# A change to a kernel

A Trainium2 kernel in raw Bass. Each change is traced through the code before it is run; then its result is given, and at the end why.

## The inputs

The reference program's inputs, by name, type and shape:

~~~text
L0_attn_x: float32 [32, 256, 128]
L0_attn_W_in: float32 [128, 256]
L0_attn_b_in: float32 [256]
L0_attn_basis_real: float32 [256, 8]
L0_attn_basis_imag: float32 [256, 8]
L0_attn_ln_w: float32 [16]
L0_attn_ln_b: float32 [16]
L0_attn_theta: float32 [8]
L0_attn_omega: float32 [8]
L0_attn_sigma: float32 [8]
L0_attn_W_sp: float32 [8, 256]
L0_attn_b_sp: float32 [256]
L0_attn_W_g: float32 [256, 256]
L0_attn_b_g: float32 [256]
L0_attn_W_out: float32 [256, 128]
L0_attn_b_out: float32 [128]
L0_attn_norm_w: float32 [128]
L0_attn_norm_b: float32 [128]
L0_ffn_Wq: float32 [128, 128]
L0_ffn_Wk: float32 [128, 128]
L0_ffn_Wv: float32 [128, 128]
L0_ffn_Wo: float32 [128, 128]
L0_ffn_g1: float32 [128]
L0_ffn_b1: float32 [128]
L0_ffn_g2: float32 [128]
L0_ffn_b2: float32 [128]
L0_ffn_Wg: float32 [128, 8]
L0_ffn_W1: float32 [8, 128, 64]
L0_ffn_W2: float32 [8, 64, 128]
~~~

## The kernel

This version passes the check below. Parts that the changes do not touch are left out, as marked.

~~~python
from contextlib import ExitStack
import concourse.bass as bass
from concourse import mybir
F32 = mybir.dt.float32
BF16 = mybir.dt.bfloat16
U32 = mybir.dt.uint32
ALU = mybir.AluOpType
ACT = mybir.ActivationFunctionType
AX_X = mybir.AxisListType.X
EPS = 1e-5
P = 128
HEADS = 16
GROUP = 4
GROUPS = HEADS // GROUP
ORDER = [8 * u + 2 * j + o for u in range(HEADS // 8) for o in range(2) for j in range(GROUP)]
SPAN = 16
TERMS = ((0, 0), (0, 1), (1, 0), (0, 2), (2, 0), (1, 1))
PART_ROW = 32
SHIFT_ROW = PART_ROW + 8 * len(TERMS)
STACK_ROWS = SHIFT_ROW + 2
UNROLL = 4
WEIGH_AT = (7, 10, 12)
P_RING = 8
GATE_COLS = 96
class Batch:
    def __init__(self, turn, offset):
        self.turn, self.offset = turn, offset
    def ago(self, n):
        return Batch(self.turn, self.offset - n)
    def past(self, n):
        return self.turn is not None or self.offset >= n
    def turnof(self, n):
        return self.offset % n
    def index(self):
        return self.offset if self.turn is None else self.turn * UNROLL + self.offset
class Count:
    def __init__(self, sem, per, every=1):
        self.sem, self.per, self.every = sem, per, every
    def at(self, b, n=None):
        value = self.per * (b.offset // self.every) + (self.per if n is None else n)
        assert value > 0
        if b.turn is None:
            return value
        return b.turn * (self.per * (UNROLL // self.every)) + value
def build(nc, x, W_in, b_in, W_sp_bias, W_g, b_g, W_out, b_out, norm_w, norm_b,
          Wq, Wk, Wv, Wo, g1, b1, g2, b2, Wgate, W1, W2, out):
    B, T, D = x.shape
    TT = T // P
    DIN = W_in.shape[1]
    FB = DIN // P
    DK = D // HEADS
    E, _, EH = W1.shape
    HB = E * EH // P
    EPB = P // EH
    N = T
    assert D == P and TT == 2 and DIN == 2 * P and DK == 8 and EPB == 2 and E == 8
    SCALE = float(DK) ** -0.5
    with ExitStack() as ctx:
        def sb(name, shape, dt=F32):
            return ctx.enter_context(nc.sbuf_tensor(name, shape, dt))
        def bank(name):
            return ctx.enter_context(nc.psum_tensor(name, [P, 512], F32))
        def sem(name):
            return ctx.enter_context(nc.semaphore(name))
        def count(name, per, every=1):
            if every == 1:
                return Count(sem(name), per)
            return [Count(sem(f"{name}{k}"), per, every) for k in range(every)]
# ... lines 69 to 71 left out
        w_in = sb("w_in", [P, DIN])
        w_inT = sb("w_inT", [P, FB, P])
        w_g = sb("w_g", [P, FB, DIN])
        b_in_c = sb("b_in_c", [P, FB])
        b_g_c = sb("b_g_c", [P, FB])
        b_sp_c = sb("b_sp_c", [P, FB])
# ... lines 78 to 110 left out
        L = sb("L", [P, 2, TT, D])
        Lb = sb("Lb", [P, TT, D])
        xb = sb("xb", [P, 2, TT, D])
        LT = sb("LT", [P, N])
        th = sb("th", [P, FB, N])
        sg = sb("sg", [P, FB, N])
# ... lines 117 to 138 left out
        k_stack = [sb(f"k_stack{k}", [STACK_ROWS, HEADS, N], BF16) for k in range(4)]
# ... lines 140 to 167 left out
        mix_wide = sb("mix_wide", [P, HB, N])
        hid = sb("hid", [P, 2, HB, N])
        hidw = sb("hidw", [P, HB, N])
        ob = sb("ob", [P, TT, D])
        mix_dram = nc.dram_tensor("mix_dram", [E, N], F32, kind="Internal").ap()
        bank_s = [bank(f"bank_s{k}") for k in range(2)]
        bank_m = [bank(f"bank_m{k}") for k in range(2)]
        bank_o = bank("bank_o")
        bank_a = bank("bank_a")
        bank_c = bank("bank_c")
        bank_d = bank("bank_d")
        carrier = sem("carrier")
        s_load_mix = sem("s_load_mix")
        s_load = sem("s_load")
        s_const = sem("s_const")
        s_zero = sem("s_zero")
        s_set = sem("s_set")
        s_copied = sem("s_copied")
        s_fold_v = sem("s_fold_v")
        s_fold_p = sem("s_fold_p")
        x_in = count("x_in", 16, 2)
        st1 = count("st1", TT)
        mv1_ok = count("mv1_ok", TT)
        ve1_ok = count("ve1_ok", 1)
        rstd1_ok = count("rstd1_ok", 1)
        L_ok = count("L_ok", TT)
        Lb_ok = count("Lb_ok", 1)
        xb_ok = count("xb_ok", 1)
        LT_up = count("LT_up", 1)
        LT_ok = count("LT_ok", 1)
        z_up = count("z_up", 1)
        th_ok = count("th_ok", FB)
        sg_ok = count("sg_ok", 1)
        gT_ok = count("gT_ok", FB)
        o_up = count("o_up", 1)
        r_ok = count("r_ok", 1)
        st2 = count("st2", TT)
        mv2_ok = count("mv2_ok", TT)
        ve2_ok = count("ve2_ok", 1)
        rstd2_ok = count("rstd2_ok", 1)
        a_ok = count("a_ok", TT)
        x1_ok = count("x1_ok", 2)
        st3 = count("st3", TT)
        mv3_ok = count("mv3_ok", TT)
        ve3_ok = count("ve3_ok", 2)
# ... lines 213 to 226 left out
        low_ok = count("low_ok", 1)
        stacked = count("stacked", 16 * 2 * len(TERMS), 2)
        m_up = count("m_up", HEADS)
        m_ok = count("m_ok", HEADS)
# ... lines 231 to 276 left out
        TURNS = (B - 4 - LOOP0) // UNROLL
        AFTER = LOOP0 + UNROLL * TURNS
        LAST = B + 3
        def slots(eng, slot):
            def batches(s, turn=None):
                def at(ahead):
                    b = s + ahead
                    return Batch(turn, b) if turn is not None or 0 <= b < B else None
                return at
            for s in range(FIRST, LOOP0):
                slot(batches(s))
            with eng.Fori(0, TURNS) as turn:
                for u in range(UNROLL):
                    slot(batches(LOOP0 + u, turn))
            for s in range(AFTER, LAST):
                slot(batches(s))
        def carry(eng, b):
            if b.turn is not None:
                eng.sem_inc(carrier, 1)
        def v_places(k):
            two = v_one[:, k, :, :, :].rearrange("p t h c -> p (t h c)").rearrange("p (u q c) -> p u q c", q=4, c=SPAN)
            return two[:, :, 0:4:3, :]
        block = ctx.enter_context(nc.Block())
        @block.sync
        def _(eng):
            def row(v):
                return v.rearrange("(o n) -> o n", o=1).broadcast_to([P, v.shape[0]])
            def cols(v):
                return v.rearrange("(c p) -> p c", p=P)
            def slot(at):
# ... lines 307 to 355 left out
            def store(b):
                eng.wait_ge(ob_ok.sem, ob_ok.at(b))
                carry(eng, b)
                eng.dma_start(out[b.index(), :, :].rearrange("(t p) d -> p t d", p=P), ob[:, :, :])\
                   .then_inc(o_out.sem, 16)
            def load_x(b):
                k = b.turnof(2)
                if b.past(2):
                    eng.wait_ge(xb_ok.sem, xb_ok.at(b.ago(2)))
                    carry(eng, b)
                    eng.wait_ge(L_ok.sem, L_ok.at(b.ago(2)))
                    carry(eng, b)
                eng.dma_start(xin[:, k, :, :], x[b.index(), :, :].rearrange("(t p) d -> p t d", p=P))\
                   .then_inc(x_in[k].sem, 16)
            def stack_up(b, part):
                for t, pair in enumerate(TERMS):
                    for which, stack in enumerate((q_stack[b.turnof(4)], k_stack[b.turnof(4)])):
                        if pair[which] == part:
                            row = PART_ROW + DK * t
                            eng.dma_start(stack[row:row + DK, :, :], parts[:, part, which, :])\
                               .then_inc(stacked[b.turnof(2)].sem, 16)
            def shift(b, half):
                k4, k2 = b.turnof(4), b.turnof(2)
                eng.wait_ge(mlo_ok.sem, mlo_ok.at(b, half + 1))
                carry(eng, b)
                eng.wait_ge(mhi_ok.sem, mhi_ok.at(b, half + 1))
                carry(eng, b)
                if b.past(4):
                    eng.wait_ge(s_up.sem, s_up.at(b.ago(4)))
                    carry(eng, b)
                hs = slice(half * (HEADS // 2), (half + 1) * (HEADS // 2))
                eng.dma_start(q_stack[k4][SHIFT_ROW:SHIFT_ROW + 1, hs, :], max_hi[:, half, :])\
                   .then_inc(shift_in[half][k2].sem, 16)
                eng.dma_start(q_stack[k4][SHIFT_ROW + 1:SHIFT_ROW + 2, hs, :], max_lo[:, half, :])\
                   .then_inc(shift_in[half][k2].sem, 16)
            mix_loads = [
                (w_in[:, :], W_in), (w_g[:, :, :], W_g.rearrange("(j p) n -> p j n", p=P)),
                (b_in_c[:, :], cols(b_in)), (b_g_c[:, :], cols(b_g)), (b_sp_c[:, :], cols(W_sp_bias)),
                (w_out[:, :, :], W_out.rearrange("(j p) n -> p j n", p=P)),
                (b_out_r[:, :], row(b_out)), (norm_w_r[:, :], row(norm_w)), (norm_b_r[:, :], row(norm_b)),
            ]
            loads = [
                (w_qkv[:, 0, :], Wq), (w_qkv[:, 1, :], Wk), (w_qkv[:, 2, :], Wv), (w_o[:, :], Wo),
                (g1_c[:, :], cols(g1)), (b1_c[:, :], cols(b1)), (g2_c[:, :], cols(g2)), (b2_c[:, :], cols(b2)),
                (w_gate[:, :], Wgate), (w_1[:, :, :], W1.rearrange("e d h -> d e h")),
                (w_2[:, :, :], W2.rearrange("(j o) h d -> (o h) j d", o=EPB)),
            ]
            assert (len(mix_loads), len(loads)) == (MIX_LOADS, LOADS)
            load_x(Batch(None, 0))
            for to, of in mix_loads:
                eng.dma_start(to, of, allow_slow_non_contiguous=True).then_inc(s_load_mix, 16)
            for to, of in loads:
                eng.dma_start(to, of, allow_slow_non_contiguous=True).then_inc(s_load, 16)
            eng.wait_ge(s_set, 2)
            copies = 0
            for stack in k_stack + q_stack[1:]:
                eng.dma_start(stack[0:PART_ROW, :, :], q_stack[0][0:PART_ROW, :, :]).then_inc(s_copied, 16)
                copies += 1
            for stack in k_stack[1:]:
                eng.dma_start(stack[SHIFT_ROW:STACK_ROWS, :, :], k_stack[0][SHIFT_ROW:STACK_ROWS, :, :])\
                   .then_inc(s_copied, 16)
                copies += 1
# ... lines 418 to 421 left out
        def _(eng):
# ... lines 423 to 428 left out
            eng.iota(iota_e[:, :], pattern=[[1, E]], base=0, channel_multiplier=0,
                     allow_small_or_imprecise_dtypes=True).then_inc(s_const, 1)
            eng.wait_ge(s_const, 4)
            eng.memset(v_one[:, :, :, :, :], 0.0).then_inc(s_zero, 1)
# ... lines 433 to 436 left out
            assert SET_POOL == 6
            eng.wait_ge(s_load_mix, 16 * MIX_LOADS)
            def wide(v):
                return v[:, :].rearrange("p (o d) -> p o d", o=1).broadcast_to([P, TT, D])
            def slot(at):
                b = at(3)
                if b:
# ... lines 444 to 451 left out
                    for t in range(TT):
                        eng.tensor_scalar(a[:, t, :], r[:, b.turnof(2), t, :], mv2[:, t, 0:1], rstd2[:, t:t + 1],
                                          ALU.subtract, ALU.mult).then_inc(a_ok.sem, 1)
                b = at(4)
                if b:
# ... lines 457 to 477 left out
                if b:
                    k = b.turnof(2)
                    eng.wait_ge(a_ok.sem, a_ok.at(b))
                    if b.past(1):
                        eng.wait_ge(x1_ok.sem, x1_ok.at(b.ago(1)))
                    eng.tensor_tensor(aw[:, :, :], a[:, :, :], wide(norm_w_r), ALU.mult).then_inc(x1_ok.sem, 1)
                    eng.wait_ge(x1_ok.sem, x1_ok.at(b, 1))
                    eng.wait_ge(xb_ok.sem, xb_ok.at(b))
                    if b.past(2):
                        eng.wait_ge(kept.sem, kept.at(b.ago(2)))
                        eng.wait_ge(L3_ok.sem, L3_ok.at(b.ago(2)))
                        eng.wait_ge(n3_ok.sem, n3_ok.at(b.ago(2)))
                    eng.tensor_tensor(x1[:, k, :, :], aw[:, :, :], xb[:, k, :, :], ALU.add)\
                       .then_inc(x1_ok.sem, 1)
                b = at(4)
                if b:
                    k = b.turnof(2)
                    eng.wait_ge(L_ok.sem, L_ok.at(b))
                    if b.past(1):
                        eng.wait_ge(r_ok.sem, r_ok.at(b.ago(1)))
                    eng.tensor_tensor(Lb[:, :, :], L[:, k, :, :], wide(b_out_r), ALU.add)\
                       .then_inc(Lb_ok.sem, 1)
                b = at(2)
                if b:
                    eng.wait_ge(mid_ok.sem, mid_ok.at(b))
                    if b.past(1):
                        eng.wait_ge(stacked[b.ago(1).turnof(2)].sem, stacked[b.ago(1).turnof(2)].at(b.ago(1)))
                    eng.tensor_tensor(parts[:, 2, :, :], rest[:, :, :], parts[:, 1, :, :], ALU.subtract)\
                       .then_inc(low_ok.sem, 1)
                b = at(4)
                if b:
                    eng.wait_ge(th_ok.sem, th_ok.at(b))
                    if b.past(1):
                        eng.wait_ge(gT_ok.sem, gT_ok.at(b.ago(1)))
                    carry(eng, b)
                    eng.tensor_scalar(sg[:, :, :], th[:, :, :], 0.5, 0.5, ALU.mult, ALU.add)\
                       .then_inc(sg_ok.sem, 1)
                b = at(3)
                if b:
                    k = b.turnof(2)
                    eng.wait_ge(ve3_ok.sem, ve3_ok.at(b))
                    if b.past(2):
                        eng.wait_ge(n3_ok.sem, n3_ok.at(b.ago(2)))
                        eng.wait_ge(L3_ok.sem, L3_ok.at(b.ago(2)))
                    eng.tensor_tensor(rstd3[:, k, :, :].rearrange("p k t -> p (k t)"),
                                      ve3[:, :, :].rearrange("p k t -> p (k t)"), minus_half[:, 0:2 * TT],
                                      ALU.pow).then_inc(rstd3_ok.sem, 1)
                b = at(-3)
                if b:
# ... lines 527 to 530 left out
                    for t in range(TT):
                        ts = slice(t * P, (t + 1) * P)
                        eng.tensor_tensor(hidw[:, :, ts], hid[:, b.turnof(2), :, ts], mix_wide[:, :, ts], ALU.mult)\
                           .then_inc(hw_ok.sem, 1)
                b = at(2)
                if b:
                    k, k4 = b.turnof(2), b.turnof(4)
                    eng.wait_ge(rstd3_ok.sem, rstd3_ok.at(b))
                    if b.past(1):
                        eng.wait_ge(L3c_ok.sem, L3c_ok.at(b.ago(1)))
                    carry(eng, b)
                    for t in range(TT):
                        eng.tensor_scalar(L3[:, t, :], x1[:, k, t, :], mv3[:, k, t, 0:1],
                                          rstd3[:, k, 0, t:t + 1], ALU.subtract, ALU.mult).then_inc(L3_ok.sem, 1)
                    if b.turn is None and b.offset == 0:
                        eng.wait_ge(s_fold_v, FOLD_V)
                    eng.wait_ge(L3_ok.sem, L3_ok.at(b))
                    if b.past(4):
                        eng.wait_ge(x2_ok.sem, x2_ok.at(b.ago(4)))
                    eng.tensor_tensor(L3c[:, k4, :, :], L3[:, :, :], wide(c_row), ALU.add).then_inc(L3c_ok.sem, 1)
                b = at(-1)
                if b:
# ... lines 553 to 561 left out
                    eng.tensor_tensor(x12[:, k4, :, :], x1_kept[:, k4, :, :], x2[:, b.turnof(2), :, :],
                                      ALU.add).then_inc(x12_ok.sem, 1)
            slots(eng, slot)
        @block.scalar
        def _(eng):
            def slot(at):
                for h in range(HEADS):
# ... lines 569 to 600 left out
                    if b and h == 6:
                        eng.wait_ge(z_up.sem, z_up.at(b))
                        if b.past(1):
                            eng.wait_ge(sg_ok.sem, sg_ok.at(b.ago(1)))
                        if b.turn is None and b.offset == 0:
                            eng.wait_ge(s_fold_v, FOLD_MIX)
                        for f in range(FB):
                            eng.activation(th[:, f, :], bank_a[:, f * N:(f + 1) * N], ACT.Tanh,
                                           bias=b_z_half[:, f:f + 1], scale=0.5).then_inc(th_ok.sem, 1)
                    b = at(-2)
                    if b and h == 13:
                        eng.wait_ge(mwT_up.sem, mwT_up.at(b))
                        if b.past(1):
                            eng.wait_ge(mw_out.sem, mw_out.at(b.ago(1)))
                        eng.activation(mix_wT[:, :], bank_d[0:E * TT, 0:P], ACT.Copy).then_inc(mwT_ok.sem, 1)
                    b = at(3)
                    if b and h == 12:
# ... lines 618 to 622 left out
                    if b and h == 14:
                        eng.wait_ge(qk_up.sem, qk_up.at(b))
                        if b.turn is None and b.offset == 0:
                            eng.wait_ge(s_fold_v, FOLD_V)
                        if b.past(1):
                            eng.wait_ge(rest_ok.sem, rest_ok.at(b.ago(1)))
# ... lines 629 to 633 left out
                    if b and h == 1:
                        eng.wait_ge(n4T_up.sem, n4T_up.at(b))
                        if b.past(2):
                            eng.wait_ge(h_up.sem, h_up.at(b.ago(2)))
                        eng.activation(n4T[:, b.turnof(2), :], bank_d[:, 0:N], ACT.Copy).then_inc(n4T_ok.sem, 1)
                    if b and h in (5, 7):
                        j0 = h - 5
# ... lines 641 to 675 left out
            def max_high(b, half):
                eng.wait_ge(mT_up.sem, mT_up.at(b, half + 1))
                if b.past(1):
                    eng.wait_ge(shift_in[half][b.turnof(2) ^ 1].sem, shift_in[half][b.turnof(2) ^ 1].at(b.ago(1)))
                eng.activation(max_hi[:, half, :], bank_c[0:HEADS // 2 * TT, 0:P], ACT.Copy).then_inc(mhi_ok.sem, 1)
            def turn_copy(b, u):
                eng.wait_ge(pv_up.sem, pv_up.at(b, 2 * u + 2))
                if b.past(1):
                    eng.wait_ge(tok_up.sem, tok_up.at(b.ago(1)))
                eng.activation(oT[:, u, :], bank_o[:, u * N:(u + 1) * N], ACT.Copy).then_inc(oT_ok.sem, 1)
            slots(eng, slot)
        @block.vector
        def _(eng):
            steps = [0]
            def folded(ins):
                steps[0] += 1
                ins.then_inc(s_fold_v, 1)
            eng.memset(q_stack[0][0:PART_ROW, :, :].bitcast(U32), 0).then_inc(s_set, 1)
            eng.memset(k_stack[0][64:STACK_ROWS, :, :].bitcast(F32), TWO_ONES).then_inc(s_set, 1)
            def fold_turned():
                eng.wait_ge(s_load_mix, 16 * MIX_LOADS)
                eng.wait_ge(s_fold_p, 1)
                folded(eng.tensor_copy(w_inT[:, :, :].rearrange("p j n -> p (j n)"), bank_a[:, 0:DIN]))
                assert steps[0] == FOLD_TURNED
            def fold_mix():
                eng.wait_ge(s_fold_p, 2)
                folded(eng.tensor_copy(w_z[:, :], bank_d[:, 0:DIN]))
                eng.wait_ge(s_fold_p, 3)
                folded(eng.tensor_tensor(b_z[:, :], bank_c[:, 0:FB], b_g_c[:, :], ALU.add))
                eng.wait_ge(s_fold_v, steps[0])
                folded(eng.tensor_scalar(b_z_half[:, :], b_z[:, :], 0.5, None, ALU.mult))
                for j in range(FB):
                    folded(eng.tensor_scalar(w_outs[:, j, :], w_out[:, j, :], b_sp_c[:, j:j + 1], None, ALU.mult))
                assert steps[0] == FOLD_MIX
            def fold_gains():
                eng.wait_ge(s_load, 16 * LOADS)
                eng.wait_ge(s_const, 4)
                for w in range(3):
                    to = w_qkvs[:, w, :]
                    of = w_qkv[:, w, :]
                    if w < 2:
                        of = of.rearrange("p (h d) -> p d h", d=DK)
                        to = to.rearrange("p (d h) -> p d h", d=DK)
                    folded(eng.tensor_scalar(to, of, g1_c[:, 0:1], SCALE if w == 0 else 1.0, ALU.mult, ALU.mult))
                folded(eng.tensor_scalar(w_1s[:, :], w_1[:, :, :].rearrange("p e h -> p (e h)"), g2_c[:, 0:1], None,
                                         ALU.mult))
                folded(eng.memset(w_gates[:, E:GATE_COLS], 0.0))
                folded(eng.tensor_scalar(w_gates[:, 0:E], w_gate[:, :], g2_c[:, 0:1], None, ALU.mult))
                folded(eng.tensor_scalar(b2_wide[:, :], ones[:, :], b2_c[:, 0:1], None, ALU.mult))
                for w in range(2):
                    folded(eng.tensor_scalar(x1[:, 0, w, :].rearrange("p (d h) -> p d h", d=DK),
                                             w_qkv[:, w, :].rearrange("p (h d) -> p d h", d=DK), 1.0, None,
                                             ALU.mult))
                assert steps[0] == FOLD_READY
            def fold_columns():
                eng.wait_ge(s_fold_p, 4)
                folded(eng.tensor_copy(b_v[:, :], bank_d[:, 0:1]))
                eng.wait_ge(s_fold_v, steps[0])
                folded(eng.tensor_scalar(b_v_wide[:, :], ones[:, :], b_v[:, 0:1], None, ALU.mult))
                assert steps[0] == FOLD_V_WIDE
                folded(eng.tensor_scalar(b_qk[:, 0:1], bank_c[:, 0:1], SCALE, None, ALU.mult))
                folded(eng.tensor_copy(b_qk[:, 1:2], bank_c[:, 1:2]))
                folded(eng.tensor_copy(b_1[:, :], bank_c[:, 2:2 + HB]))
            def fold_rows():
                eng.wait_ge(s_fold_p, 5)
                folded(eng.tensor_copy(c_row[:, :], bank_s[0][:, 0:D]))
                folded(eng.tensor_copy(b_gate_r[:, :], bank_s[0][:, D:D + E]))
                assert steps[0] == FOLD_V
                eng.wait_ge(s_fold_v, FOLD_V)
            def stats(src, st, st_ok):
                for t in range(TT):
                    eng.bn_stats(st[:, t, :], src[:, t, :]).then_inc(st_ok.sem, 1)
            def moments(st, st_ok, mv, ok, b):
                for t in range(TT):
                    eng.wait_ge(st_ok.sem, st_ok.at(b, t + 1))
                    carry(eng, b)
                    eng.bn_aggr(mv[:, t, :], st[:, t, :]).then_inc(ok.sem, 1)
            def centred(to, src, mv, rs, ok, b):
                for t in range(TT):
                    eng.tensor_scalar(to[:, t, :], src[:, t, :], mv[:, t, 0:1], rs[:, t:t + 1],
                                      ALU.subtract, ALU.mult).then_inc(ok.sem, 1)
            def epsilon(ve, mv, ok, mv_ok, read, b):
                if b.past(1):
                    eng.wait_ge(read.sem, read.at(b.ago(1)))
                eng.wait_ge(mv_ok.sem, mv_ok.at(b))
                eng.tensor_scalar(ve[:, :], mv[:, :, 1], EPS, None, ALU.add).then_inc(ok.sem, 1)
            def slot(at):
                for h in range(HEADS):
# ... lines 764 to 770 left out
                    if b:
                        if h == 4:
# ... lines 773 to 778 left out
                            eng.tensor_tensor(on[:, :, :, :].rearrange("p t h d -> p (t h) d"),
                                              tok[:, :, :, 0:DK].rearrange("p t h d -> p (t h) d"),
                                              r_sum[:, :, :].rearrange("p t (h o) -> p (t h) o", o=1)
                                              .broadcast_to([P, TT * HEADS, DK]), ALU.mult).then_inc(on_ok.sem, 1)
                        if h == 9:
                            eng.wait_ge(att_up.sem, att_up.at(b))
                            eng.wait_ge(L3c_ok.sem, L3c_ok.at(b))
                            if b.past(2):
                                eng.wait_ge(n4_ok.sem, n4_ok.at(b.ago(2)))
                                eng.wait_ge(x12_ok.sem, x12_ok.at(b.ago(2)))
                            eng.tensor_tensor(x2[:, b.turnof(2), :, :].rearrange("p t d -> p (t d)"),
                                              bank_c[:, 0:TT * D],
                                              L3c[:, b.turnof(4), :, :].rearrange("p t d -> p (t d)"), ALU.add)\
                               .then_inc(x2_ok.sem, 1)
                    b = at(4)
                    if b:
                        k = b.turnof(2)
                        if h == 8:
                            eng.wait_ge(sg_ok.sem, sg_ok.at(b))
                            if b.past(1):
                                eng.wait_ge(o_up.sem, o_up.at(b.ago(1)))
                            for f in range(FB):
                                eng.scalar_tensor_tensor(gT[:, f, :], bank_a[:, f * N:(f + 1) * N], b_z[:, f:f + 1],
                                                         sg[:, f, :], ALU.add, ALU.mult).then_inc(gT_ok.sem, 1)
                        if h == 10:
                            eng.wait_ge(o_up.sem, o_up.at(b))
                            eng.wait_ge(Lb_ok.sem, Lb_ok.at(b))
                            if b.past(2):
                                eng.wait_ge(a_ok.sem, a_ok.at(b.ago(2)))
                            eng.tensor_tensor(r[:, k, :, :].rearrange("p t d -> p (t d)"), bank_a[:, 0:TT * D],
                                              Lb[:, :, :].rearrange("p t d -> p (t d)"), ALU.add)\
                               .then_inc(r_ok.sem, 1)
                    b = at(-3)
                    if b and h == 15:
                        eng.wait_ge(y_up.sem, y_up.at(b))
                        eng.wait_ge(x12_ok.sem, x12_ok.at(b))
                        if b.past(1):
                            eng.wait_ge(o_out.sem, o_out.at(b.ago(1)))
                        eng.tensor_tensor(ob[:, :, :].rearrange("p t d -> p (t d)"), bank_d[:, 0:TT * D],
                                          x12[:, b.turnof(4), :, :].rearrange("p t d -> p (t d)"), ALU.add)\
                           .then_inc(ob_ok.sem, 1)
                    b = at(-2)
                    if b and h == 3:
# ... lines 822 to 824 left out
                        for t in range(TT):
                            ins = eng.tensor_tensor(gate[:, t, :], bank_d[:, t * GATE_COLS:t * GATE_COLS + E],
                                                    b_gate_r[:, :], ALU.add)
                        ins.then_inc(gate_ok.sem, 1)
                    b = at(4)
# ... lines 830 to 839 left out
                    if b:
# ... lines 841 to 844 left out
                        eng.tensor_reduce(neg_max[:, b.turnof(2), h, :],
                                          bank_m[h % 2][:, :].rearrange("p (t n) -> p t n", t=TT), AX_X, ALU.max,
                                          negate=True).then_inc(m_ok.sem, 1)
                    b = at(-2)
                    if b:
                        if h == 10:
# ... lines 851 to 854 left out
                            for t in range(TT):
                                for n in range(2):
                                    eng.tensor_scalar(pick[:, n, t, :], iota_e[:, :], top_atf[:, t, n:n + 1],
                                                      prob2[:, n, t:t + 1], ALU.is_equal, ALU.mult)\
                                       .then_inc(pick_ok.sem, 1)
                        if h == 11:
                            eng.wait_ge(pick_ok.sem, pick_ok.at(b))
                            if b.past(1):
                                eng.wait_ge(mwT_up.sem, mwT_up.at(b.ago(1)))
                            eng.tensor_tensor(mix_w[:, :, :].rearrange("p e t -> p t e"), pick[:, 0, :, :], pick[:, 1, :, :], ALU.add)\
                               .then_inc(mw_ok.sem, 1)
                    b = at(4)
                    if b and b.turn is None and b.offset == 0:
                        if h == 1:
                            fold_turned()
                        if h == 2:
                            fold_mix()
                        if h == 3:
                            fold_gains()
                        if h == 8:
                            fold_columns()
                        if h == 11:
                            fold_rows()
                    if b:
                        k = b.turnof(2)
                        if h == 0:
                            if b.past(1):
                                eng.wait_ge(ve1_ok.sem, ve1_ok.at(b.ago(1)))
                                eng.wait_ge(L_ok.sem, L_ok.at(b.ago(1)))
                            moments(stats1, st1, mv1, mv1_ok, b)
                            epsilon(ve1, mv1, ve1_ok, mv1_ok, rstd1_ok, b)
                        if h == 13:
                            if b.past(1):
                                eng.wait_ge(ve2_ok.sem, ve2_ok.at(b.ago(1)))
                                eng.wait_ge(a_ok.sem, a_ok.at(b.ago(1)))
# ... lines 890 to 893 left out
                    if b:
# ... lines 895 to 903 left out
                        if h == 7:
                            if b.past(1):
                                eng.wait_ge(rstd3_ok.sem, rstd3_ok.at(b.ago(1)))
                            eng.wait_ge(mv3_ok.sem, mv3_ok.at(b))
                            eng.tensor_scalar(ve3[:, 0, :], mv3[:, k, :, 1], EPS, None, ALU.add)\
                               .then_inc(ve3_ok.sem, 1)
                            eng.tensor_scalar(ve3[:, 1, :], mv3[:, k, :, 1], 1.0 + EPS, EPS * EPS, ALU.mult, ALU.add)\
# ... lines 911 to 940 left out
                    if b:
                        if h == 3:
                            eng.wait_ge(gate_ok.sem, gate_ok.at(b))
                            carry(eng, b)
                            for t in range(TT):
                                eng.max(top[:, t, :], gate[:, t, :]).then_inc(top_ok.sem, 1)
                        if h == 4:
                            for t in range(TT):
                                eng.wait_ge(top_ok.sem, top_ok.at(b, t + 1))
                                carry(eng, b)
                                eng.max_index(top_at[:, t, :], top[:, t, :], gate[:, t, :]).then_inc(at_ok.sem, 1)
                            if b.past(1):
# ... lines 953 to 960 left out
                        if h == 6:
                            eng.wait_ge(eg_ok.sem, eg_ok.at(b))
                            eng.tensor_scalar(denom[:, :], e_gap[:, :], 1.0, None, ALU.add).then_inc(den_ok.sem, 1)
                            eng.wait_ge(den_ok.sem, den_ok.at(b))
                            eng.reciprocal(prob2[:, 0, :], denom[:, :]).then_inc(p1_ok.sem, 1)
                        if h == 7:
                            eng.wait_ge(p1_ok.sem, p1_ok.at(b))
                            eng.tensor_tensor(prob2[:, 1, :], prob2[:, 0, :], e_gap[:, :], ALU.mult)\
                               .then_inc(p2_ok.sem, 1)
            def max_low(b, half):
                eng.wait_ge(mhi_ok.sem, mhi_ok.at(b, half + 1))
                if b.past(1):
                    eng.wait_ge(shift_in[half][b.turnof(2) ^ 1].sem, shift_in[half][b.turnof(2) ^ 1].at(b.ago(1)))
                eng.tensor_tensor(max_lo[:, half, :], bank_c[0:HEADS // 2 * TT, 0:P], max_hi[:, half, :],
                                  ALU.subtract).then_inc(mlo_ok.sem, 1)
            slots(eng, slot)
        @block.tensor
        def _(eng):
            eng.wait_ge(s_load_mix, 16 * MIX_LOADS)
            eng.wait_ge(s_const, 4)
            for j in range(FB):
                ins = eng.transpose(bank_a[:, j * P:(j + 1) * P], w_in[:, j * P:(j + 1) * P], ident[:, :])
            ins.then_inc(s_fold_p, 1)
            eng.wait_ge(s_fold_v, FOLD_TURNED)
            for j in range(FB):
                ins = eng.matmul(bank_d[:, 0:DIN], w_inT[:, j, :], w_g[:, j, :], start=(j == 0), stop=(j == FB - 1))
            ins.then_inc(s_fold_p, 1)
            for f in range(FB):
                for j in range(FB):
                    ins = eng.matmul(bank_c[:, f:f + 1], w_g[:, j, f * P:(f + 1) * P], b_in_c[:, j:j + 1],
                                     start=(j == 0), stop=(j == FB - 1))
            ins.then_inc(s_fold_p, 1)
            def fold_columns():
                eng.wait_ge(s_fold_v, FOLD_READY)
                ins = eng.matmul(bank_d[:, 0:1], w_qkv[:, 2, :], b1_c[:, 0:1], start=True, stop=True)
                for w in range(2):
                    ins = eng.matmul(bank_c[:, w:w + 1], x1[:, 0, w, :], b1_c[:, 0:1], start=True, stop=True)
                for j in range(HB):
                    ins = eng.matmul(bank_c[:, 2 + j:3 + j],
                                     w_1[:, :, :].rearrange("p e h -> p (e h)")[:, j * P:(j + 1) * P],
                                     b2_c[:, 0:1], start=True, stop=True)
                ins.then_inc(s_fold_p, 1)
            def fold_rows():
                eng.wait_ge(s_fold_v, FOLD_V_WIDE)
                ins = eng.matmul(bank_s[0][:, 0:D], b_v_wide[:, :], w_o[:, :], start=True, stop=True)
                ins = eng.matmul(bank_s[0][:, D:D + E], b2_wide[:, :], w_gate[:, :], start=True, stop=True)
                ins.then_inc(s_fold_p, 1)
            def slot(at):
                for h in range(HEADS):
                    b = at(0)
                    if b:
# ... lines 1012 to 1016 left out
                        for t in range(TT):
                            ins = eng.matmul(bank_s[h % 2][:, t * N:(t + 1) * N],
                                             k_stack[k][:, ORDER[h], t * P:(t + 1) * P], q_stack[k][:, ORDER[h], :],
                                             start=True, stop=True)
                        ins.then_inc(s_up.sem, 1)
                    b = at(1)
# ... lines 1023 to 1062 left out
                    b = at(1)
                    if b and h == 10:
                        turn_max(b, 0)
                    b = at(-1)
                    if b and h == 8:
                        eng.wait_ge(onT_ok.sem, onT_ok.at(b))
                        for t in range(TT):
                            ins = eng.matmul(bank_c[:, t * D:(t + 1) * D], onT[:, t * P:(t + 1) * P], w_o[:, :],
                                             start=True, stop=True)
                        ins.then_inc(att_up.sem, 1)
                    b = at(4)
                    if b and b.turn is None and b.offset == 0:
                        if h == 7:
                            fold_columns()
                        if h == 10:
                            fold_rows()
                    if b:
                        k = b.turnof(2)
                        if h == 3:
                            eng.wait_ge(L_ok.sem, L_ok.at(b))
                            LT_free(b, at)
                            for t in range(TT):
                                ins = eng.transpose(bank_a[:, t * P:(t + 1) * P], L[:, k, t, :], ident[:, :])
                            ins.then_inc(LT_up.sem, 1)
                        if h == 5:
                            eng.wait_ge(LT_ok.sem, LT_ok.at(b))
                            if b.turn is None and b.offset == 0:
                                eng.wait_ge(s_fold_v, FOLD_TURNED + 1)
                            for f in range(FB):
                                ins = eng.matmul(bank_a[:, f * N:(f + 1) * N], w_z[:, f * P:(f + 1) * P], LT[:, :],
                                                 start=True, stop=True)
                            ins.then_inc(z_up.sem, 1)
                        if h == 9:
                            eng.wait_ge(gT_ok.sem, gT_ok.at(b))
                            for t in range(TT):
                                for f in range(FB):
                                    ins = eng.matmul(bank_a[:, t * D:(t + 1) * D], gT[:, f, t * P:(t + 1) * P],
                                                     w_outs[:, f, :], start=(f == 0), stop=(f == FB - 1))
                            ins.then_inc(o_up.sem, 1)
                    b = at(3)
# ... lines 1103 to 1177 left out
            def LT_free(b, at):
                if b.past(2):
                    eng.wait_ge(v_ok.sem, v_ok.at(b.ago(2)))
                elif b.past(1):
                    eng.wait_ge(r_ok.sem, r_ok.at(b.ago(1)))
# ... lines 1183 to 1201 left out
                if not odd:
                    if b.past(1) or g // 2 > 0:
                        eng.wait_ge(oT_ok.sem, oT_ok.at(b, g // 2))
                for t in range(TT):
                    for j in range(GROUP):
                        h = GROUP * g + j
                        ins = eng.matmul(bank_o[32 * j:32 * (j + 1), u * N:(u + 1) * N],
                                         v_one[:, k, t, ORDER[h], :], probs[:, h % P_RING, t, :],
                                         start=(not odd and t == 0), stop=(odd and t == TT - 1))
                ins.then_inc(pv_up.sem, 1)
            slots(eng, slot)
TWO_ONES = 1.0 + 0x3F80 / 2 ** 23
MIX_LOADS = 9
LOADS = 11
FOLD_TURNED = 1
FOLD_MIX = 6
FOLD_READY = 15
FOLD_V_WIDE = 17
FOLD_V = 22
SET_POOL = 6
_INS = ["L0_attn_x", "L0_attn_W_in", "L0_attn_b_in", "L0_attn_b_sp", "L0_attn_W_g", "L0_attn_b_g", "L0_attn_W_out",
        "L0_attn_b_out", "L0_attn_norm_w", "L0_attn_norm_b", "L0_ffn_Wq", "L0_ffn_Wk", "L0_ffn_Wv", "L0_ffn_Wo",
        "L0_ffn_g1", "L0_ffn_b1", "L0_ffn_g2", "L0_ffn_b2", "L0_ffn_Wg", "L0_ffn_W1", "L0_ffn_W2"]
def kernel(**inputs):
    import numpy as _np
# ... lines 1227 to 1231 left out
    for name in _INS:
        v = _np.ascontiguousarray(inputs[name])
        arrays[f"in_{name}_dram"] = v
        args.append(nc.dram_tensor(f"in_{name}_dram", v.shape, _mybir.dt.from_np(v.dtype), kind="ExternalInput").ap())
    shape = inputs["L0_attn_x"].shape
    args.append(nc.dram_tensor("out_0_dram", shape, _mybir.dt.float32, kind="ExternalOutput").ap())
# ... lines 1238 to 1241 left out
~~~

## The check

Each version is built for the chip and then run in the instruction-level simulator with its race detector on. The run must end, and the outputs must be finite and agree with the reference within bounds. A version can fail by a data race, a semaphore race, a deadlock, NaN or inf, wrong values, a read of memory that it has not written, or a refusal by the build. The simulator fills memory that was never written with NaN and refuses most reads of bytes that still belong to an earlier tile.

## Change 1, to the kernel above

~~~diff
--- before.py
+++ after.py
@@ -177,6 +177,7 @@
         bank_c = bank("bank_c")
         bank_d = bank("bank_d")
         carrier = sem("carrier")
+        s_load_z = sem("s_load_z")
         s_load_mix = sem("s_load_mix")
         s_load = sem("s_load")
         s_const = sem("s_const")
@@ -197,7 +198,7 @@
         LT_ok = count("LT_ok", 1)
         z_up = count("z_up", 1)
         th_ok = count("th_ok", FB)
-        sg_ok = count("sg_ok", 1)
+        sg_ok = count("sg_ok", FB)
         gT_ok = count("gT_ok", FB)
         o_up = count("o_up", 1)
         r_ok = count("r_ok", 1)
@@ -388,9 +389,11 @@
                    .then_inc(shift_in[half][k2].sem, 16)
                 eng.dma_start(q_stack[k4][SHIFT_ROW + 1:SHIFT_ROW + 2, hs, :], max_lo[:, half, :])\
                    .then_inc(shift_in[half][k2].sem, 16)
+            z_loads = [
+                (w_in[:, :], W_in), (w_g[:, :, :], W_g.rearrange("(j p) n -> p j n", p=P)), (b_in_c[:, :], cols(b_in)),
+            ]
             mix_loads = [
-                (w_in[:, :], W_in), (w_g[:, :, :], W_g.rearrange("(j p) n -> p j n", p=P)),
-                (b_in_c[:, :], cols(b_in)), (b_g_c[:, :], cols(b_g)), (b_sp_c[:, :], cols(W_sp_bias)),
+                (b_g_c[:, :], cols(b_g)), (b_sp_c[:, :], cols(W_sp_bias)),
                 (w_out[:, :, :], W_out.rearrange("(j p) n -> p j n", p=P)),
                 (b_out_r[:, :], row(b_out)), (norm_w_r[:, :], row(norm_w)), (norm_b_r[:, :], row(norm_b)),
             ]
@@ -400,7 +403,9 @@
                 (w_gate[:, :], Wgate), (w_1[:, :, :], W1.rearrange("e d h -> d e h")),
                 (w_2[:, :, :], W2.rearrange("(j o) h d -> (o h) j d", o=EPB)),
             ]
-            assert (len(mix_loads), len(loads)) == (MIX_LOADS, LOADS)
+            assert (len(z_loads), len(mix_loads), len(loads)) == (Z_LOADS, MIX_LOADS, LOADS)
+            for to, of in z_loads:
+                eng.dma_start(to, of, allow_slow_non_contiguous=True).then_inc(s_load_z, 16)
             load_x(Batch(None, 0))
             for to, of in mix_loads:
                 eng.dma_start(to, of, allow_slow_non_contiguous=True).then_inc(s_load_mix, 16)
@@ -506,12 +511,13 @@
                        .then_inc(low_ok.sem, 1)
                 b = at(4)
                 if b:
-                    eng.wait_ge(th_ok.sem, th_ok.at(b))
                     if b.past(1):
                         eng.wait_ge(gT_ok.sem, gT_ok.at(b.ago(1)))
-                    carry(eng, b)
-                    eng.tensor_scalar(sg[:, :, :], th[:, :, :], 0.5, 0.5, ALU.mult, ALU.add)\
-                       .then_inc(sg_ok.sem, 1)
+                    for f in range(FB):
+                        eng.wait_ge(th_ok.sem, th_ok.at(b, f + 1))
+                        carry(eng, b)
+                        eng.tensor_scalar(sg[:, f, :], th[:, f, :], 0.5, 0.5, ALU.mult, ALU.add)\
+                           .then_inc(sg_ok.sem, 1)
                 b = at(3)
                 if b:
                     k = b.turnof(2)
@@ -691,16 +697,14 @@
                 steps[0] += 1
                 ins.then_inc(s_fold_v, 1)
             eng.memset(q_stack[0][0:PART_ROW, :, :].bitcast(U32), 0).then_inc(s_set, 1)
-            eng.memset(k_stack[0][64:STACK_ROWS, :, :].bitcast(F32), TWO_ONES).then_inc(s_set, 1)
             def fold_turned():
-                eng.wait_ge(s_load_mix, 16 * MIX_LOADS)
                 eng.wait_ge(s_fold_p, 1)
                 folded(eng.tensor_copy(w_inT[:, :, :].rearrange("p j n -> p (j n)"), bank_a[:, 0:DIN]))
                 assert steps[0] == FOLD_TURNED
             def fold_mix():
-                eng.wait_ge(s_fold_p, 2)
+                eng.wait_ge(s_fold_p, 3)
                 folded(eng.tensor_copy(w_z[:, :], bank_d[:, 0:DIN]))
-                eng.wait_ge(s_fold_p, 3)
+                eng.wait_ge(s_load_mix, 16 * MIX_LOADS)
                 folded(eng.tensor_tensor(b_z[:, :], bank_c[:, 0:FB], b_g_c[:, :], ALU.add))
                 eng.wait_ge(s_fold_v, steps[0])
                 folded(eng.tensor_scalar(b_z_half[:, :], b_z[:, :], 0.5, None, ALU.mult))
@@ -708,6 +712,7 @@
                     folded(eng.tensor_scalar(w_outs[:, j, :], w_out[:, j, :], b_sp_c[:, j:j + 1], None, ALU.mult))
                 assert steps[0] == FOLD_MIX
             def fold_gains():
+                eng.memset(k_stack[0][64:STACK_ROWS, :, :].bitcast(F32), TWO_ONES).then_inc(s_set, 1)
                 eng.wait_ge(s_load, 16 * LOADS)
                 eng.wait_ge(s_const, 4)
                 for w in range(3):
@@ -794,10 +799,10 @@
                     if b:
                         k = b.turnof(2)
                         if h == 8:
-                            eng.wait_ge(sg_ok.sem, sg_ok.at(b))
                             if b.past(1):
                                 eng.wait_ge(o_up.sem, o_up.at(b.ago(1)))
                             for f in range(FB):
+                                eng.wait_ge(sg_ok.sem, sg_ok.at(b, f + 1))
                                 eng.scalar_tensor_tensor(gT[:, f, :], bank_a[:, f * N:(f + 1) * N], b_z[:, f:f + 1],
                                                          sg[:, f, :], ALU.add, ALU.mult).then_inc(gT_ok.sem, 1)
                         if h == 10:
@@ -865,16 +870,14 @@
                                .then_inc(mw_ok.sem, 1)
                     b = at(4)
                     if b and b.turn is None and b.offset == 0:
-                        if h == 1:
-                            fold_turned()
                         if h == 2:
                             fold_mix()
                         if h == 3:
                             fold_gains()
-                        if h == 8:
+                        if h == 15:
                             fold_columns()
-                        if h == 11:
-                            fold_rows()
+                    if b and b.turn is None and b.offset == 1 and h == 4:
+                        fold_rows()
                     if b:
                         k = b.turnof(2)
                         if h == 0:
@@ -973,22 +976,23 @@
                     eng.wait_ge(shift_in[half][b.turnof(2) ^ 1].sem, shift_in[half][b.turnof(2) ^ 1].at(b.ago(1)))
                 eng.tensor_tensor(max_lo[:, half, :], bank_c[0:HEADS // 2 * TT, 0:P], max_hi[:, half, :],
                                   ALU.subtract).then_inc(mlo_ok.sem, 1)
+            fold_turned()
             slots(eng, slot)
         @block.tensor
         def _(eng):
-            eng.wait_ge(s_load_mix, 16 * MIX_LOADS)
+            eng.wait_ge(s_load_z, 16 * Z_LOADS)
             eng.wait_ge(s_const, 4)
             for j in range(FB):
                 ins = eng.transpose(bank_a[:, j * P:(j + 1) * P], w_in[:, j * P:(j + 1) * P], ident[:, :])
-            ins.then_inc(s_fold_p, 1)
-            eng.wait_ge(s_fold_v, FOLD_TURNED)
-            for j in range(FB):
-                ins = eng.matmul(bank_d[:, 0:DIN], w_inT[:, j, :], w_g[:, j, :], start=(j == 0), stop=(j == FB - 1))
             ins.then_inc(s_fold_p, 1)
             for f in range(FB):
                 for j in range(FB):
                     ins = eng.matmul(bank_c[:, f:f + 1], w_g[:, j, f * P:(f + 1) * P], b_in_c[:, j:j + 1],
                                      start=(j == 0), stop=(j == FB - 1))
+            ins.then_inc(s_fold_p, 1)
+            eng.wait_ge(s_fold_v, FOLD_TURNED)
+            for j in range(FB):
+                ins = eng.matmul(bank_d[:, 0:DIN], w_inT[:, j, :], w_g[:, j, :], start=(j == 0), stop=(j == FB - 1))
             ins.then_inc(s_fold_p, 1)
             def fold_columns():
                 eng.wait_ge(s_fold_v, FOLD_READY)
@@ -1072,10 +1076,10 @@
                         ins.then_inc(att_up.sem, 1)
                     b = at(4)
                     if b and b.turn is None and b.offset == 0:
-                        if h == 7:
+                        if h == 10:
                             fold_columns()
-                        if h == 10:
-                            fold_rows()
+                    if b and b.turn is None and b.offset == 1 and h == 0:
+                        fold_rows()
                     if b:
                         k = b.turnof(2)
                         if h == 3:
@@ -1211,7 +1215,8 @@
                 ins.then_inc(pv_up.sem, 1)
             slots(eng, slot)
 TWO_ONES = 1.0 + 0x3F80 / 2 ** 23
-MIX_LOADS = 9
+Z_LOADS = 3
+MIX_LOADS = 6
 LOADS = 11
 FOLD_TURNED = 1
 FOLD_MIX = 6
~~~

### Trace

1. Hunks in order.
- New semaphore `s_load_z`.
- `sg_ok` counts FB = 2 per batch instead of 1.
- `w_in`, `w_g`, `b_in_c` move to `z_loads`; six loads stay in `mix_loads`.
- `z_loads` issue first, on `s_load_z`.
- Pool: `sg` is written per f, each after `th_ok.at(b, f + 1)`, each with a `carry`.
- Vector: the `k_stack[0]` memset leaves the head; `fold_turned` drops `s_load_mix`; `fold_mix` waits `s_fold_p` 3, then `s_load_mix`.
- The memset (`s_set`) opens `fold_gains`.
- Vector h == 8: `sg_ok` is waited per f before each read of `bank_a`.
- Vector: `fold_columns` goes to h == 15 of batch 0, `fold_rows` to h == 4 of batch 1.
- `fold_turned()` runs before `slots`.
- Tensor head: waits `s_load_z`; `bank_c` matmuls come before the `bank_d` ones.
- Tensor: `fold_columns` goes to h == 10 of batch 0, `fold_rows` to h == 0 of batch 1.
- `Z_LOADS = 3`, `MIX_LOADS = 6`.

2. Load counts. `z_loads` has 3 entries and `mix_loads` 6, so the assert holds. Tensor waits for 48, the full count on `s_load_z`, before reading `w_in`, `w_g`, `b_in_c`. `fold_turned` reads only `bank_a`, guarded by `s_fold_p` 1. `fold_mix` waits for 96 before `b_g_c`, `w_out`, `b_sp_c`. Pool's wait on 96 still covers `b_out_r` and `norm_w_r`. Every loaded tensor keeps a full-count wait.

3. Head order and step counts. `s_fold_p` 1 is now the transposes into `bank_a`, 2 the `bank_c` sums, 3 the `bank_d` product. The `bank_c` matmuls overlap Vector's copy out of `bank_a`, a different bank. `fold_mix` waits for 3, which covers both `bank_d` and `bank_c`. Python call order gives turned 1, mix 2 to 6, gains 9 more to 15, columns 16, 17, then 18 to 20, rows 21, 22. These match `FOLD_TURNED`, `FOLD_MIX`, `FOLD_READY`, `FOLD_V_WIDE`, `FOLD_V`.

4. Can the moved memset deadlock Sync? Sync stops at `eng.wait_ge(s_set, 2)` until Vector reaches h == 3 of batch 0. On printed lines Vector needs before that only `s_fold_p`, `s_load_mix`, its own `s_fold_v` and batch 0's statistics, and `load_x(Batch(None, 0))` and all loads are issued ahead of the wait. The memset precedes the `s_load` wait. The copies of rows 80:82 still follow `s_set` 2. The place of the `st1` statistics in Vector's slot is left out; printed lines form no cycle.

5. Can the moved folds deadlock? Chain: Vector gains (15) → Tensor `fold_columns`, h == 10 → `s_fold_p` 4 → Vector h == 15 (17) → Tensor `fold_rows`, next slot h == 0 → `s_fold_p` 5 → Vector h == 4 (22). Each wait is met by an earlier point of the other engine. Pool's `FOLD_V` wait belongs to `at(2)`, a slot later, and Scalar's sits at h == 14. The chain runs forward only.

6. Banks of the moved folds. Tensor `fold_columns` writes `bank_d[:, 0:1]` and `bank_c[:, 0:2 + HB]` after `FOLD_READY` = 15, which includes the `w_z` copy (2) and the `b_z` read (3). Vector's h == 10 read is of `bank_a`, so it does not meet them. `fold_rows` writes `bank_s[0]`, read by Vector after `s_fold_p` 5, three slots before batch 0's scores at `at(0)`. Some other writers of `bank_c` and `bank_d` are left out.

7. Scratch `x1[:, 0, w, :]`. Tensor reads it in `fold_columns`. At h == 7 that read preceded `o_up` (h == 9), and the chain `o_up` → `r` → `a` → Pool's write of `x1[:, k]` followed. At h == 10 it comes after `o_up`, so that chain no longer covers it. Vector passes `s_fold_p` 4 at h == 15, so any Pool wait on a Vector increment of the following slot restores the order. Pool's lines 444 to 451 and 457 to 477, just before the `x1` write, are left out, so this place is neither shown safe nor shown faulty.

8. `sg_ok` values. With per = 2, `sg_ok.at(b, f + 1)` is 1, 2 for batch 0, 3, 4 for batch 1, and 2b + 1, 2b + 2 for any batch; in the loop the turn adds 2·4 = 8, matching Pool's 8 increments per turn. Scalar's `sg_ok.at(b.ago(1))` is now the full 2b, so `th` is rewritten after both Pool reads. Pool still waits the full `gT_ok.at(b.ago(1))` before writing `sg`. The two Pool instructions touch disjoint halves of `th` and `sg`. Tensor's h == 9 write of `bank_a` waits full `gT_ok`, which implies `sg_ok` 2b + 2 and `th_ok` 2b + 2. `carrier` gains increments and has no printed waiter. SBUF data order is intact.

9. `bank_a` between Scalar and Vector. `bank("bank_a")` is `[P, 512]` fp32, 2048 bytes per partition, exactly one bank. T = 2·128, so N = 256. Scalar at h == 6 runs `eng.activation(th[:, f, :], bank_a[:, f * N:(f + 1) * N], ACT.Tanh, ...)`: f = 0 reads columns 0:256 and raises `th_ok` to 1, f = 1 reads 256:512 and raises it to 2. Vector at h == 8 runs `scalar_tensor_tensor(gT[:, f, :], bank_a[:, f * N:(f + 1) * N], ...)`. Both use all 128 partitions.

10. What ordered them before? Pool waited `th_ok.at(b)` = 2 for batch 0, then raised `sg_ok` to 1, and Vector waited for that before either read. Both Scalar reads were complete. After the change Vector's f = 0 read waits `sg_ok` ≥ 1, raised by Pool's f = 0 instruction, which waits only `th_ok` ≥ 1. Scalar's f = 1 read of `bank_a[:, 256:512]` is outside that chain.

11. Does another wait close it? For batch 0 `b.past(1)` is false, so the `o_up` wait is skipped; for later batches it names Tensor's work of the batch before. Vector's earlier printed waits in batch 0's slot are `s_fold_p`, `s_load_mix`, `s_load`, `s_const`, `s_fold_v`, `st1`, `mv1_ok`, none raised by Scalar after its second Tanh. `at(3)` and lower return None in that slot, since no batch below 0 exists, so those branches add no wait. The Trainium skill, "PSUM — Partial Sum Buffer", states that two different engines on one bank and quadrant at once raise a collision, ScalarE read against VectorE read included, even on disjoint columns, and that guarding must go by bank rather than address. Scalar's read of columns 256:512 and Vector's read of columns 0:256 of `bank_a` are thus an unordered pair in one bank, first at batch 0, h == 8, and at the same place for middle and last batches unless an unprinted wait covers them there.

12. Weighing. The build asserts hold, no printed cycle exists, and the values are unchanged. The missing order of step 11 follows from printed lines and is missing on every schedule, though actual overlap in time is narrow, since Pool's instruction lies between. It is met at h == 8 of batch 0, before the open `x1` question of step 7, which arises in the next slot and would be a data race too. A pass needs the detector to ignore read against read in a bank and the unprinted Pool lines to cover `x1`. The forecast is a PSUM bank conflict on `bank_a`, reported as a data race.

Verdict before the run: it fails with a data race (chance of passing: 27 in 100).

### Result

The version failed with a data race.

~~~text
PsumBankConflict: PSUM bank conflict (core 0): DVE READ(bank_a) and the earlier Activation READ(bank_a) both use PSUM bank 5, partitions 0-31, and nothing orders them: the earlier instruction is Activation instruction #3 and engine DVE is only synchronized with Activation instructions through #2.
Prior Instruction I-1560 : ACT Activation out=[dt.float32@th_set+256:[[512, 128], [1, 256]]] in=[dt.float32@bank_a_set+256:[[512, 128], [1, 256]], dt.float32@b_z_half_set+1:[[2, 128], [1, 1]], 0.5, 0] func=ActivationFunctionType.Tanh  update:S[th_ok]++1
Current Instruction I-3091 : DVE TensorScalarPtr wait:S[sg_ok]>=1 out=[dt.float32@gT_set:[[512, 128], [1, 256]]] in=[dt.float32@bank_a_set:[[512, 128], [1, 256]], dt.float32@b_z_set:[[2, 128], [1, 1]], dt.float32@sg_set:[[512, 128], [1, 256]]] op0=AluOpType.add reverse0=False op1=AluOpType.mult reverse1=False apply_transpose=False is_tensor_scalar_addr=False is_scalar_tensor_tensor=True is_tensor_tensor_scan=False negate_second_output=False  update:S[gT_ok]++1
~~~

## Trying a fix

Steps 9 to 11 found this. DVE's gT instruction for f = 0 waits only sg_ok >= 1, which carries Activation through #2; Activation #3 is the Tanh on bank_a+256, in the same PSUM bank 5. Vector needs the full th_ok before its first read.

~~~diff
--- before.py
+++ after.py
@@ -800,4 +800,5 @@
                         k = b.turnof(2)
                         if h == 8:
+                            eng.wait_ge(th_ok.sem, th_ok.at(b))
                             if b.past(1):
                                 eng.wait_ge(o_up.sem, o_up.at(b.ago(1)))
~~~

th_ok.at(b) is 2b + 2, so both Tanh reads of bank_a finish before either Vector read in every batch, while sg_ok stays split per half. Scalar raises th_ok without needing this Vector instruction, so no cycle appears. Remaining risks are faults hidden so far: the x1 scratch, likely ordered by Pool's left-out waits on Vector's next slot, and unprinted users of bank_c and bank_d beside the moved folds. A pass is more likely than not. Chance of passing: 80 in 100.

The patched version passed the check.

The run confirms that Vector's full `th_ok` wait removes the reported conflict and that the check finds no second fault; the patched version was not run on a chip. It cures the fault. Vector's first half can still run beside Pool's second `sg` half; only its overlap with the second Tanh is given up, which the shared bank forbids. The forecast's reason for `x1` guessed at left-out lines, and the pass does not show which wait orders it. Some other users of `bank_c` and `bank_d` also stand in left-out lines, so their order rests on the check alone.

## Why change 1 failed

The Trainium skill, "PSUM — Partial Sum Buffer", gives the deciding rule: order two engines by bank and quadrant, even for reads of disjoint columns. Before the change, Pool's wait for both Tanh increments ahead of its single `sg_ok` increment gave that order. A chip is exposed if the reads overlap: that page reports a collision error and wrong read data. Overlap needs the second Tanh to outlast Pool's first instruction.

The trace in hindsight. Steps 9 to 11 decided it, and they hold: one bank, a chain that covers only the first Tanh, and no other wait that closes it.

Steps 4, 6 and 7 left questions to left-out lines. The patched version keeps the moved memset, the moved folds and the h == 10 read of `x1`, so the check reports neither a deadlock nor a race there. Step 12's doubt is settled: the detector does count read against read within a bank.

To carry over. When a wait on a full count is split into per-slice waits, check whether the full wait also kept two engines off the same PSUM bank. Column slices inside one bank share its quadrants, so accesses to them by two different engines need ordering, reads against reads included.
